# A change to a kernel

A Trainium2 kernel in raw Bass. Each change is traced through the code before it is run; then its result is given, and at the end why.

## The inputs

From the reference program:

~~~python
kernel_name = 'mk_audio_tower_d1_tok_audfeat768_r4_4eade9'
~~~

The reference program's inputs, by name, type and shape:

~~~text
x: float32 [128, 125, 192]
L0_tok_gamma: float32 [192]
L0_tok_beta: float32 [192]
L0_tok_w: float32 [192]
L0_tok_b: float32 [1]
L0_attn_w_qkv: float32 [192, 2304]
L0_attn_w_out: float32 [768, 192]
L0_attn_b_out: float32 [192]
L0_ffn_shared_gate: float32 [192, 384]
L0_ffn_shared_up: float32 [192, 384]
L0_ffn_shared_down: float32 [384, 192]
L0_ffn_routed_gate: float32 [3, 192, 384]
L0_ffn_routed_up: float32 [3, 192, 384]
L0_ffn_routed_down: float32 [3, 384, 192]
L0_ffn_router_w: float32 [192, 3]
L0_ffn_routing_bias: float32 [3]
~~~

## The kernel

This version passes the check below. Parts that the changes do not touch are left out, as marked.

~~~python
from contextlib import ExitStack
import concourse.bass as bass
from concourse import mybir
ALU = mybir.AluOpType
ACT = mybir.ActivationFunctionType
F32 = mybir.dt.float32
F32R = mybir.dt.float32r
F16 = mybir.dt.float16
I16 = mybir.dt.int16
U32 = mybir.dt.uint32
AX_X = mybir.AxisListType.X
LN_EPS = 1e-5
HEADS = 12
DH = 64
TOPK = 2
class Group:
    def __init__(self, reg, off=0):
        self.reg, self.off = reg, off
    def __add__(self, n):
        return Group(self.reg, self.off + n)
    def count(self, per, k):
        fixed = self.off * per + k
        return fixed if self.reg is None else self.reg * per + fixed
    def index(self):
        return self.count(1, 0)
def wait(eng, sem, g, per, k):
    v = g.count(per, k)
    if not isinstance(v, int) or v > 0:
        eng.wait_ge(sem, v)
def wait_apart(eng, sem, g, per, k, passed):
    wait(eng, sem, g, per, k)
    eng.sem_inc(passed, 1)
def audio_tower_kernel(nc, x, gamma, beta, tok_w, tok_b, w_qkv, w_out, b_out, sh_gate, sh_up, sh_down,
                       rt_gate, rt_up, rt_down, router_w, routing_bias, out):
    B, N, D = x.shape
    KEEP = int(N * 0.7)
    GB = 4
    NG = B // GB
    TOK = GB * KEEP
    NT = 3
    TT = TOK // NT
    D1 = 128
    D2 = D - D1
    INNER = HEADS * DH
    E = rt_gate.shape[0]
    NE = E + 1
    I = sh_gate.shape[1]
    IC = I // 128
    HC = NE * IC
    QK = 2 * INNER // 128
    OC = INNER // 128
    HU = GB
    UNITS = HEADS
    PH = HEADS // 2
    VH = INNER // 2
    NV = 2 * NT
    NPR = NV + QK
# ... lines 58 to 67 stand in the diff
    with ExitStack() as ctx:
        def sb(name, shape, dt=F32):
# ... lines 70 to 78 stand in the diff
        earlier = sb("earlier", [N, N])
        place = sb("place", [N, NP, TT], I16)
        gw = sb("gw", [128, D])
        token = sb("token", [N, GB], F16)
        bias_o = sb("bias_o", [128, D])
        bias_r = sb("bias_r", [128, E])
        score0 = sb("score0", [128, 2])
# ... lines 86 to 98 stand in the diff
        mask = sb("mask", [N, NP, TT], F16)
# ... lines 100 to 130 stand in the diff
        keep = sb("keep", [TT, NT, E])
        den = sb("den", [TT, NT, 2])
        rden = sb("rden", [TT, NT])
        cw = sb("cw", [TT, NT, E])
# ... lines 135 to 148 stand in the diff
        def bank(k, parts, cols):
            return ps[0:parts, k, 0:cols]
        def qk_chunk(n):
            c, k = divmod(n - NV, 2)
# ... lines 153 to 155 left out
        assert all(n < NV or qk_chunk(n) >= OC for n in DVE_OUT)
        def copied(eng, g, n):
# ... lines 158 to 168 stand in the diff
            def bcast(dst, src, done):
                sp.dma_start(dst, src.partition_broadcast(128)).then_inc(S[done], 16)
            def load_x(g):
                v = g.index()
                src = x[v * GB:v * GB + GB] if isinstance(v, int) else x[bass.ds(v * GB, GB), :, :]
# ... lines 174 to 200 stand in the diff
                for b, t in PAIRS:
                    lo, hi = max(b * KEEP, t * TT), min((b + 1) * KEEP, (t + 1) * TT)
                    sp.dma_start(v1[lo - b * KEEP:hi - b * KEEP, b, :],
                                 vt[lo - t * TT:hi - t * TT, t, :]).then_inc(S["ld_v"], 16)
# ... lines 205 to 208 left out
            sp.dma_start(score0[:, 1:2], tok_b.partition_broadcast(128)).then_inc(S["ld_const"], 16)
            load_piece(0)
# ... lines 211 to 231 stand in the diff
                    load_x(g + 2)
                if ffn:
                    store(g + -1)
                if nxt:
# ... lines 236 to 245 left out
        def _(pe):
            mm = nc.tensor.matmul
            def rank_rows(g):
                wait(pe, S["f_score"], g, 1, 1)
                wait(pe, S["h2s"], g + -2, 2, 2)
                for b in range(GB):
                    last = mm(ps[0:N, 3, b * N:(b + 1) * N], score[:, 2, b:b + 1].to_broadcast([N, N]),
                              ident[0:N, 0:N], start=True, stop=True, is_transpose=True)
                last.then_inc(S["f_bc"], 1)
            def select(g):
                wait(pe, S["f_mask"], g, GB, GB)
                for t in range(NT):
                    mine = [n for n, (b, u) in enumerate(PAIRS) if u == t]
                    for n in mine:
                        last = mm(ps[0:TT, 3, 4 * t:4 * t + 1], mask[:, n, :], token[:, PAIRS[n][0]:PAIRS[n][0] + 1],
                                  start=(n == mine[0]), stop=(n == mine[-1]))
                last.then_inc(S["f_sel"], 1)
            def to_features(banks, done):
                for k in range(3):
                    for t in range(NT):
                        last = mm(ps[:, banks[k], t * TT:(t + 1) * TT], xs[:, t, 128 * k:128 * (k + 1)].bitcast(F32),
# ... lines 267 to 274 left out
            def project(g, rows, experts):
                wait(pe, S["xev_a"], g, 2, 2)
                wait(pe, S["xev_d"], g, 1, 1)
                for n in range(NPR):
                    bk = GU0 + n % 4
                    if n < 4:
                        wait(pe, S["comb"], g + -2, CS, CS)
                    else:
                        m = n - 4
                        if m in DVE_OUT:
# ... lines 285 to 307 stand in the diff
                        rank_rows(rows)
                    if n == 12 and experts is not None:
# ... lines 310 to 312 left out
            def scores(g, k):
                copied(pe, g, NV + 2 * k + 1)
                if k == 0:
                    wait(pe, S["yev_d"], g + -1, 1, 1)
                    wait(pe, S["yev_a"], g + -1, 2, 2)
                else:
                    wait(pe, S["sexp"], g, HU * UNITS, 2 * HU * k)
                for b in range(GB):
                    for odd in range(2):
                        rows, cols = slice(DH * odd, DH * (odd + 1)), slice(KEEP * b, KEEP * (b + 1))
                        last = mm(ps[0:KEEP, odd, cols], qk[rows, k, cols], qk[rows, OC + k, cols], start=True, stop=True)
                last.then_inc(S["s_pe"], 1)
            def transpose_p(g, u):
                wait(pe, S["pnm"], g, UNITS, u + 1)
# ... lines 327 to 333 stand in the diff
                wait(pe, S["pte"], g, UNITS, 2 * k + 2)
                if k == 0:
# ... lines 336 to 340 left out
                for b in range(GB):
                    for odd in range(2):
                        u = 2 * k + odd
                        last = mm(ps[DH * odd:DH * (odd + 1), 3, b * KEEP:(b + 1) * KEEP], v1[:, b, DH * u:DH * (u + 1)],
                                  pT[:, odd, b, :], start=True, stop=True)
                last.then_inc(S["pv_pe"], 1)
            def gate_up(g, c, projected):
                if c == 0:
# ... lines 349 to 356 stand in the diff
                    wait(pe, S["hts"], g, HC, c - 1)
                e, ic = divmod(c, IC)
                for up in range(2):
                    if c < 2 and projected:
                        m = NPR - 1 - (NPR - 1 - 2 * c - up) % 4
# ... lines 362 to 385 stand in the diff
                wait(pe, S["oev_d"], g, OC // 2, OC // 2)
                if nxt:
                    wait(pe, S["xev_a"], g + 1, 2, 1)
# ... lines 389 to 395 stand in the diff
                        last = mm(dst, oT[:, c, TT * t:TT * (t + 1)], w_o[:, c, :], start=(c == 0), stop=(c == OC - 1))
                    if t >= NT - 2:
                        last.then_inc(S["wo_pe"], 1)
# ... lines 399 to 403 left out
            def step(g, ffn, nxt, nxt2, attn=True):
                for k in range(PH + 1):
                    if attn and 0 < k < PH:
                        scores(g, k)
                    if nxt and k == 0:
                        select(g + 1)
                    if attn and k >= 1:
# ... lines 411 to 426 stand in the diff
                if nxt:
                    project(g + 1, g + 2 if nxt2 else None, g)
                elif attn:
                    experts_to_features(g)
            pe.wait_ge(S["c_ident"], 2)
# ... lines 432 to 440 left out
            step(Group(None, NG - 2), True, True, False)
            step(Group(None, NG - 1), True, False, False)
            step(Group(None, NG), True, False, False, attn=False)
        @block.scalar
# ... lines 445 to 454 stand in the diff
                af(xs[:, :, 0:D], xn[:, :, :], ACT.Copy).then_inc(S["x_hi"], 1)
            def high_part_experts(g, nxt):
                wait(act, S["y_norm"], g, NT, NT)
                if nxt:
                    wait(act, S["xt_pe"], g + 1, 3, 3)
# ... lines 460 to 470 stand in the diff
                if n >= NV:
                    af(qk[:, qk_chunk(n), :], bank(GU0 + n % 4, 128, TOK), ACT.Copy,
                       scale=-SCALE if qk_chunk(n) < OC else 1.0).then_inc(S["prj_a"], 1)
                else:
                    t, f = divmod(n, 2)
# ... lines 476 to 485 stand in the diff
                if u >= 2:
                    wait(act, S["pv_pe"], g, PH, u // 2)
                af(pT[:, u % 2, :, :], bank(2, KEEP, HU * KEEP).rearrange("q (a n) -> q a n", a=HU),
# ... lines 489 to 497 stand in the diff
            def router_exp(g):
                wait(act, S["rz"], g, 1, 1)
                af(ez[:, :, :], z[:, :, :], ACT.Exp, scale=-1.0).then_inc(S["rexp"], 1)
            def step(g, ffn, nxt, nxt2, attn=True):
                for k in range(PH + 1):
# ... lines 503 to 512 left out
                    if ffn and k < PH:
                        tanh_gate(g + -1, 2 * k + 1)
                    if attn and k in (1, 3, 5):
# ... lines 516 to 526 stand in the diff
                    for n in ACT_OUT[0:5]:
                        projected(g + 1, n)
                if attn:
                    high_part_experts(g, nxt)
                if nxt:
                    for n in ACT_OUT[5:10]:
# ... lines 533 to 539 stand in the diff
                if attn:
                    router_exp(g)
            first = Group(None)
            centre(first)
            for k in range(NPQ):
                split_weights(k)
# ... lines 546 to 552 stand in the diff
            step(first + 1, True, True, True)
            with act.Fori(2, NG - 2) as i:
                step(Group(i), True, True, True)
            step(Group(None, NG - 2), True, True, False)
            step(Group(None, NG - 1), True, False, False)
            step(Group(None, NG), True, False, False, attn=False)
        @block.vector
        def _(dve):
# ... lines 561 to 569 stand in the diff
                    v.bn_stats(bst[:, b, :], xt[:, b, :]).then_inc(S["f_bn"], 1)
                wait(dve, S["f_bn"], g, GB, GB)
# ... lines 572 to 575 left out
                wait(dve, S["f_xc"], g, GB, 0)
                v.tensor_scalar(neg_mean[:, :], mv[:, :, 0], -1.0, None, ALU.mult).then_inc(S["f_negmu"], 1)
# ... lines 578 to 584 stand in the diff
                v.tensor_tensor(score[:, 1, :], score[:, 0, :], rstd[:, :], ALU.mult).then_inc(S["f_scale"], 1)
                wait(dve, S["f_scale"], g, 1, 1)
                v.tensor_scalar(score[:, 2, :], score[:, 1, :], score0[0:N, 0:1], None, ALU.add).then_inc(S["f_score"], 1)
# ... lines 588 to 597 left out
            def masks(g):
# ... lines 599 to 606 left out
                for b in range(GB):
                    mine = [n for n, (c, t) in enumerate(PAIRS) if c == b]
# ... lines 609 to 637 left out
            def normalise_tile(src, k, t):
                v.tensor_scalar(xn[:, t, :], src[:, t, :], lmv[:, t, 0:1], lrs[:, t:t + 1], ALU.subtract,
# ... lines 640 to 646 stand in the diff
                    v.tensor_copy(qk[:, qk_chunk(n), :], bank(GU0 + n % 4, 128, TOK)).then_inc(S["prj_d"], 1)
                else:
                    t, f = divmod(n, 2)
                    v.tensor_copy(vt[:, t, VH * f:VH * (f + 1)], bank(GU0 + n % 4, TT, VH)).then_inc(S["prj_d"], 1)
            def row_max(g, k):
                wait(dve, S["s_pe"], g, PH, k + 1)
                if k >= 2:
                    wait(dve, S["sexp"], g, HU * UNITS, 2 * HU * (k - 1))
                v.tensor_reduce(nmx[:, k % 2, :, :], ps[0:KEEP, 0:2, 0:HU * KEEP].rearrange("q o (a m) -> q o a m", a=HU),
                                AX_X, ALU.min).then_inc(S["snmx"], 1)
            def normalise_weights(g, u):
# ... lines 658 to 702 stand in the diff
                wait(dve, S["wo_pe"], g, 2, 1)
                v.tensor_tensor(h2[:, 0:2, :], ps[0:TT, 3, 0:2 * D].rearrange("q (t d) -> q t d", t=2), hb[:, 0:2, :],
                                ALU.add).then_inc(S["h2s"], 1)
                wait(dve, S["wo_pe"], g, 2, 2)
                v.tensor_tensor(h2[:, 2, :], ps[0:TT, 0, 0:D], hb[:, 2, :], ALU.add).then_inc(S["h2s"], 1)
                wait(dve, S["h2s"], g, 2, 2)
            def router_dots(g, t):
                if t == 0:
# ... lines 711 to 718 stand in the diff
                wait(dve, S["rdot"], g, E * NT, E * NT)
                v.tensor_tensor(z[:, :, :], z[:, :, :], bias_r[0:TT, :].unsqueeze(1).to_broadcast([TT, NT, E]),
                                ALU.add).then_inc(S["rz"], 1)
            def router_probs(g):
                wait(dve, S["rexp"], g, 1, 1)
                v.tensor_scalar(ez[:, :, :], ez[:, :, :], 1.0, None, ALU.add).then_inc(S["rone"], 1)
# ... lines 725 to 729 left out
            def step(g, ffn, nxt, nxt2, attn=True):
                for k in range(PH + 1):
# ... lines 732 to 743 left out
                    if ffn and k < PH:
                        gated(g + -1, 2 * k)
                    if attn and k in (3, 5):
                        out_features(g, k - 2)
                    if ffn and k < PH:
                        hidden(g + -1, 2 * k)
                    if k == (2 if attn else 0) and (g.reg is not None or g.off > 0):
                        router_share(g + -1)
                    if attn and k < PH:
                        normalise_weights(g, 2 * k + 1)
                    if nxt and k == 1:
                        wait(dve, S["ld_h"], g + 1, 16 * NT, 16 * NT)
                    if nxt and k in (1, 2, 3):
# ... lines 757 to 759 left out
                    if nxt and k == 4:
                        wait_to_normalise(g + 1, "x", "y", g + -1)
                        normalise_tile(h, "x", 0)
                        normalise_tile(h, "x", 1)
# ... lines 764 to 786 stand in the diff
                if nxt:
                    projected(g + 1, 3)
                if attn:
                    normalise(h2, g, "y", "x", g + 1 if nxt else g)
# ... lines 791 to 813 left out
            v.tensor_tensor(gw[:, :], gw[:, :], wrow[:, :], ALU.mult).then_inc(S["c_gw"], 1)
# ... lines 815 to 817 left out
            v.tensor_tensor(score0[:, 0:1], score0[:, 0:1], score0[:, 1:2], ALU.add).then_inc(S["c_s0"], 1)
# ... lines 819 to 823 left out
            dve.wait_ge(S["c_mask"], 2 + NP + 1)
# ... lines 825 to 828 left out
            kept_numbers(first)
            split_low(0)
# ... lines 831 to 838 stand in the diff
            ln_stats(h, first, "x")
            normalise(h, first, "x", "y", first + -1)
# ... lines 841 to 857 left out
        def _(pool):
# ... lines 859 to 903 left out
            def router_pick(g):
# ... lines 905 to 917 left out
                q.tensor_tensor(keep[:, :, 2], cmp[:, :, 1], cmp[:, :, 2], ALU.mult).then_inc(S["rcmp"], 1)
                wait_apart(pool, S["rcmp"], g, 4, 4, S["passed_p"])
                q.tensor_scalar(keep[:, :, :], keep[:, :, :], -1.0, 1.0, ALU.mult, ALU.add).then_inc(S["rkeep"], 1)
                wait(pool, S["rkeep"], g, 4, 1)
                q.tensor_tensor(keep[:, :, :], keep[:, :, :], pr[:, :, :], ALU.mult).then_inc(S["rkeep"], 1)
                wait(pool, S["rkeep"], g, 4, 2)
                q.tensor_tensor(den[:, :, 0], keep[:, :, 0], keep[:, :, 1], ALU.add).then_inc(S["rkeep"], 1)
                wait(pool, S["rkeep"], g, 4, 3)
                q.tensor_tensor(den[:, :, 1], den[:, :, 0], keep[:, :, 2], ALU.add).then_inc(S["rkeep"], 1)
# ... lines 927 to 955 stand in the diff
                    residual_bias(g + 1)
                if attn:
# ... lines 958 to 994 left out
~~~

## The check

Each version is built for the chip and then run in the instruction-level simulator with its race detector on. The run must end, and the outputs must be finite and agree with the reference within bounds. A version can fail by a data race, a semaphore race, a deadlock, NaN or inf, wrong values, a read of memory that it has not written, or a refusal by the build. The simulator fills memory that was never written with NaN and refuses most reads of bytes that still belong to an earlier tile.

## Change 1, to the kernel above

~~~diff
--- before.py
+++ after.py
@@ -58,10 +58,11 @@
     WC = 3 * INNER + NE * 2 * I
     PIECE = 768
     NPQ = 3 * INNER // PIECE
-    NPW = WC // PIECE
-    PIECES = [2, 0, 1] + list(range(NPQ, NPW))
+    PIECES = [2, 0, 1]
+    EP = [(e, k) for e in range(NE) for k in range(3)]
+    assert 2 * I == PIECE
     SCALE = DH ** -0.5
-    assert TOK % NT == 0 and TOK <= 512 and NE * IC == UNITS and 2 * I == PIECE and E == 3 and TOPK == 2
+    assert TOK % NT == 0 and TOK <= 512 and NE * IC == UNITS and E == 3 and TOPK == 2
     PAIRS = [(b, t) for b in range(GB) for t in range(NT)
              if b * KEEP < (t + 1) * TT and (b + 1) * KEEP > t * TT]
     NP = len(PAIRS)
@@ -70,9 +71,10 @@
             return ctx.enter_context(nc.sbuf_tensor(name, shape, dt))
         def sem(name):
             return ctx.enter_context(nc.semaphore(name))
-        w_hi = sb("w_hi", [128, 2, WC], F32R)
-        w_lo = sb("w_lo", [128, 2, WC], F32R)
-        w_down = sb("w_down", [128, NE, IC, D])
+        w_hi = sb("w_hi", [128, WC], F32R)
+        w_lo = sb("w_lo", [128, WC], F32R)
+        w_rest = sb("w_rest", [128, WC], F32R)
+        w_down = sb("w_down", [128, NE, IC, 2 * D], F32R)
         w_o = sb("w_o", [128, OC, D])
         w_router = sb("w_router", [128, E, D])
         ident = sb("ident", [128, 128])
@@ -86,13 +88,11 @@
         neg_half = sb("neg_half", [128, GB])
         eps = sb("eps", [128, GB])
         xt = sb("xt", [N, GB, D])
-        xc = sb("xc", [N, GB, D])
         bst = sb("bst", [N, GB, 6])
         mv = sb("mv", [N, GB, 2])
         rstd = sb("rstd", [N, GB])
         neg_mean = sb("neg_mean", [N, GB])
         score = sb("score", [N, 3, GB])
-        junk = sb("junk", [N, 2, N])
         rk = sb("rk", [N, 4, GB])
         row0 = sb("row0", [TT, NT])
         idx = sb("idx", [TT, NT], U32)
@@ -100,31 +100,36 @@
         h = sb("h", [TT, NT, D])
         hb = sb("hb", [TT, NT, D])
         h2 = sb("h2", [TT, NT, D])
-        acc = sb("acc", [TT, NT, D])
+        acc = sb("acc", [TT, NT, 2 * D])
         xn = sb("xn", [TT, NT, D])
         xs = sb("xs", [TT, NT, 3 * 128], F32R)
         lst = sb("lst", [TT, NT, 6])
         lmv = sb("lmv", [TT, NT, 2])
         lrs = sb("lrs", [TT, NT])
-        xT = sb("xT", [128, 3, TOK], F32R)
-        yT = sb("yT", [128, 3, TOK], F32R)
+        xT = sb("xT", [128, 4, TOK], F32R)
+        yT = sb("yT", [128, 4, TOK], F32R)
         qk = sb("qk", [128, QK, TOK])
         oT = qk[:, 0:OC, :]
         v1 = sb("v1", [KEEP, GB, INNER])
         vt = sb("vt", [TT, NT, INNER])
-        p = sb("p", [KEEP, 4, HU, KEEP])
+        p_v = sb("p", [128, 2 * HU * KEEP])
+        p = p_v[0:KEEP, :].rearrange("q (r a n) -> q r a n", r=2, a=HU)
+        rjunk = p_v[0:TT, 0:2 * D].rearrange("q (r d) -> q r d", r=2)
+        junk = p_v[0:N, 2 * D:2 * D + 2 * N].rearrange("q (r n) -> q r n", r=2)
         pT = sb("pT", [KEEP, 2, HU, KEEP])
         nmx = sb("nmx", [KEEP, 2, 2, HU])
         psum = sb("psum", [KEEP, 4, HU])
         rsum = sb("rsum", [KEEP, 4, HU])
-        hT = sb("hT", [128, HC, TOK])
-        th = sb("th", [128, 2, TOK])
-        stage = hT[:, :, :].rearrange("p c n -> p (c n)")[:, 0:4 * PIECE].rearrange(
-            "p (r a n) -> p r a n", r=2, a=2)
-        spare = hT[:, :, :].rearrange("p c n -> p (c n)")[:, 4 * PIECE:4 * PIECE + 2 * D]
+        h_hi = sb("h_hi", [128, HC, TOK], F32R)
+        h_lo = sb("h_lo", [128, HC, TOK], F32R)
+        th_v = sb("th", [128, 4 * I])
+        th = th_v[:, 0:4 * TOK].rearrange("p (r n) -> p r n", r=4)
+        stage = qk[:, :, :].rearrange("p c n -> p (c n)")[:, 0:4 * PIECE].rearrange("p (r a n) -> p r a n", r=2, a=2)
+        stage_e = th_v[:, :].rearrange("p (r n) -> p r n", r=2)
+        spare = qk[:, :, :].rearrange("p c n -> p (c n)")[:, 4 * PIECE:4 * PIECE + (2 + E) * D]
         wrow, brow = spare[:, 0:D], spare[:, D:2 * D]
+        rows_r = spare[0:TT, 2 * D:(2 + E) * D]
         z = sb("z", [TT, NT, E])
-        rjunk = sb("rjunk", [TT, E, D])
         ez = sb("ez", [TT, NT, E])
         pr = sb("pr", [TT, NT, E])
         cmp = sb("cmp", [TT, NT, 6])
@@ -135,14 +140,14 @@
         ps = ctx.enter_context(nc.psum_tensor("ps", [128, 8, 512], F32))
         GU0 = 4
         names = """ld_const ld_bias ld_w0 ld_w1 ld_x st_out ld_small
-            c_ident c_mask c_ones c_neg c_gw c_bw c_s0 c_rw w_his w_los_d w_los_p
+            c_ident c_mask c_neg c_gw c_bw c_s0 c_rw w_his w_los e_his e_los e_rows ld_e0 ld_e1
             f_bn f_aggr f_negmu f_eps f_rstd f_xc f_dot f_scale f_score f_bc f_rank f_rk f_mask
             f_sel f_row f_idx ld_h ld_v hbs
             x_bn x_aggr x_eps x_rstd x_norm x_hi x_lo
             y_bn y_aggr y_eps y_rstd y_norm y_hi y_lo
             xt_pe xev_a xev_d prj prj_a prj_d
             s_pe snmx sexp srec pnm t_pe pte pv_pe oev_a oev_d wo_pe h2s
-            yt_pe yev_a yev_d gate_pe up_pe tanhs silus hts dn_pe comb
+            yt_pe yev_a yev_d gate_pe up_pe tanhs silus hts h_his h_los dn_pe comb total
             passed_d passed_p passed_s
             rdot rz rexp rone rprob rcmp rkeep rden_s cws""".split()
         S = {n: sem("s_" + n) for n in names}
@@ -158,11 +163,15 @@
             d, a = sum(m <= n for m in DVE_OUT), sum(m <= n for m in ACT_OUT)
             wait(eng, S["prj_a"], g, len(ACT_OUT), a)
             wait(eng, S["prj_d"], g, len(DVE_OUT), d)
-        TERMS = [("lo", 0, 0), ("hi", 0, 2), ("lo", 1, 1), ("hi", 1, 1), ("hi", 0, 0)]
-        half = {"hi": w_hi, "lo": w_lo}
-        CS = 4 * NT
-        def tile_and_pair(n):
-            return [(0, 0), (1, 0), (0, 1), (1, 1), (2, 0), (2, 1)][n]
+        TERMS = [(w_lo, 0), (w_hi, 3), (w_rest, 2), (w_rest, 1), (w_hi, 0)]
+        CS = NE * NT
+        def stage_of_rows(m):
+            return stage_e[:, m % 2, :].rearrange("p (a n) -> p a n", a=2)
+        def stage_of_down(m):
+            return stage_e[:, m % 2, 0:IC * D].rearrange("p (c d) -> p c d", c=IC)
+        def columns(m):
+            e, k = EP[m]
+            return slice(3 * INNER + (2 * e + k) * I, 3 * INNER + (2 * e + k + 1) * I)
         block = ctx.enter_context(nc.Block())
         @block.sync
         def _(sp):
@@ -174,27 +183,30 @@
                 sp.dma_start(xt[:, :, :], src.rearrange("b n d -> n b d")).then_inc(S["ld_x"], 16)
             def load_piece(k):
                 if k >= 2:
-                    if k - 2 < NPQ:
-                        sp.wait_ge(S["w_los_d"], k - 1)
-                    else:
-                        sp.wait_ge(S["w_los_p"], k - 1 - NPQ)
-                if k < NPQ:
-                    c = PIECES[k]
-                    parts = [(w_qkv[:, PIECE * c:PIECE * (c + 1)], 0, PIECE)]
+                    sp.wait_ge(S["w_los"], k - 1)
+                w = w_qkv[:, PIECE * PIECES[k]:PIECE * (PIECES[k] + 1)]
+                sp.dma_start(stage[:, k % 2, 0, :], w[0:D1, :]).then_inc(S[f"ld_w{k % 2}"], 16)
+                sp.dma_start(stage[0:D2, k % 2, 1, :], w[D1:D, :]).then_inc(S[f"ld_w{k % 2}"], 16)
+                sp.dma_start(stage[D2:2 * D2, k % 2, 1, :], w[D1:D, :]).then_inc(S[f"ld_w{k % 2}"], 16)
+            def load_experts_piece(m):
+                if m >= 2:
+                    sp.wait_ge(S["e_los"], m - 1)
+                e, k = EP[m]
+                if k == 2:
+                    w = sh_down if e == 0 else rt_down[e - 1]
+                    sp.dma_start(stage_of_down(m), w.rearrange("(c p) d -> p c d", p=128)).then_inc(S[f"ld_e{m % 2}"], 16)
                 else:
-                    e = k - NPQ
-                    gt, up = (sh_gate, sh_up) if e == 0 else (rt_gate[e - 1], rt_up[e - 1])
-                    parts = [(gt, 0, I), (up, I, 2 * I)]
-                for w, a, b in parts:
-                    sp.dma_start(stage[:, k % 2, 0, a:b], w[0:D1, :]).then_inc(S[f"ld_w{k % 2}"], 16)
-                    sp.dma_start(stage[0:D2, k % 2, 1, a:b], w[D1:D, :]).then_inc(S[f"ld_w{k % 2}"], 16)
-                    sp.dma_start(stage[D2:2 * D2, k % 2, 1, a:b], w[D1:D, :]).then_inc(S[f"ld_w{k % 2}"], 16)
+                    w = (sh_gate, sh_up)[k] if e == 0 else (rt_gate, rt_up)[k][e - 1]
+                    st = stage_of_rows(m)
+                    sp.dma_start(st[:, 0, :], w[0:D1, :]).then_inc(S[f"ld_e{m % 2}"], 16)
+                    sp.dma_start(st[0:D2, 1, :], w[D1:D, :]).then_inc(S[f"ld_e{m % 2}"], 16)
+                    sp.dma_start(st[D2:2 * D2, 1, :], w[D1:D, :]).then_inc(S[f"ld_e{m % 2}"], 16)
             def store(g):
-                wait_apart(sp, S["comb"], g, CS, CS, S["passed_s"])
+                wait_apart(sp, S["total"], g, 1, 1, S["passed_s"])
                 v = g.index()
                 flat = out.rearrange("b k d -> (b k) d")
                 dst = flat[v * TOK:(v + 1) * TOK] if isinstance(v, int) else flat[bass.ds(v * TOK, TOK), :]
-                sp.dma_start(dst.rearrange("(t q) d -> q t d", t=NT), acc[:, :, :]).then_inc(S["st_out"], 16)
+                sp.dma_start(dst.rearrange("(t q) d -> q t d", t=NT), acc[:, :, 0:D]).then_inc(S["st_out"], 16)
             def align_v(g):
                 wait_apart(sp, S["prj_a"], g, len(ACT_OUT), sum(n < NV for n in ACT_OUT), S["passed_s"])
                 wait_apart(sp, S["prj_d"], g, len(DVE_OUT), sum(n < NV for n in DVE_OUT), S["passed_s"])
@@ -211,21 +223,18 @@
             load_piece(1)
             bcast(bias_o[:, :], b_out, "ld_bias")
             bcast(bias_r[:, :], routing_bias, "ld_bias")
-            sp.dma_start(rjunk[:, :, :].rearrange("q e d -> q (e d)"),
+            sp.dma_start(rows_r,
                          router_w.rearrange("d e -> (d e)").partition_broadcast(TT)).then_inc(S["ld_bias"], 16)
             for k in range(2, NPQ):
                 load_piece(k)
             sp.dma_start(w_o[:, :, :], w_out.rearrange("(c p) d -> p c d", p=128)).then_inc(S["ld_small"], 16)
-            sp.dma_start(w_down[:, 0, :, :], sh_down.rearrange("(c p) d -> p c d", p=128)).then_inc(S["ld_small"], 16)
-            for e in range(E):
-                sp.dma_start(w_down[:, e + 1, :, :],
-                             rt_down[e].rearrange("(c p) d -> p c d", p=128)).then_inc(S["ld_small"], 16)
             sp.wait_ge(S["f_dot"], GB)
             load_x(Group(None, 1))
-            for k in range(NPQ, NPW):
-                if k == NPQ + 2:
-                    align_v(Group(None))
-                load_piece(k)
+            load_experts_piece(0)
+            load_experts_piece(1)
+            align_v(Group(None))
+            for m in range(2, len(EP)):
+                load_experts_piece(m)
             def step(g, ffn, nxt, nxt2):
                 if nxt2:
                     wait_apart(sp, S["f_dot"], g + 1, GB, GB, S["passed_s"])
@@ -285,23 +294,22 @@
                             wait(pe, S["prj_d"], g, len(DVE_OUT), DVE_OUT.index(m) + 1)
                         else:
                             wait(pe, S["prj_a"], g, len(ACT_OUT), ACT_OUT.index(m) + 1)
-                    if g.reg is None and g.off == 0 and n in (0, NV, NV + 1):
-                        k = 1 if n == 0 else 2 + n - NV
+                    if g.reg is None and g.off == 0 and n in (0, NV):
+                        k = 1 if n == 0 else NPQ
                         pe.wait_ge(S["w_his"], k)
-                        pe.wait_ge(S["w_los_d"], k)
+                        pe.wait_ge(S["w_los"], k)
                     if n >= NV:
                         c = qk_chunk(n)
                         dst = bank(bk, 128, TOK)
                     else:
                         t, f = divmod(n, 2)
                         dst = bank(bk, TT, VH)
-                    for k, (hl, wc, xk) in enumerate(TERMS):
-                        w = half[hl]
+                    for k, (w, xk) in enumerate(TERMS):
                         if n >= NV:
-                            last = mm(dst, w[:, wc, 128 * c:128 * (c + 1)], xT[:, xk, :], start=(k == 0), stop=(k == 4))
+                            last = mm(dst, w[:, 128 * c:128 * (c + 1)], xT[:, xk, :], start=(k == 0), stop=(k == 4))
                         else:
                             c0 = 2 * INNER + VH * f
-                            last = mm(dst, xT[:, xk, TT * t:TT * (t + 1)], w[:, wc, c0:c0 + VH],
+                            last = mm(dst, xT[:, xk, TT * t:TT * (t + 1)], w[:, c0:c0 + VH],
                                       start=(k == 0), stop=(k == 4))
                     last.then_inc(S["prj"], 1)
                     if n == 5 and rows is not None:
@@ -327,7 +335,7 @@
                 if u > 0:
                     wait(pe, S["pte"], g, UNITS, u)
                 for b in range(GB):
-                    last = mm(ps[0:KEEP, 2, b * KEEP:(b + 1) * KEEP], p[:, u % 4, b, :], ident[0:KEEP, 0:KEEP],
+                    last = mm(ps[0:KEEP, 2, b * KEEP:(b + 1) * KEEP], p[:, u % 2, b, :], ident[0:KEEP, 0:KEEP],
                               start=True, stop=True, is_transpose=True)
                 last.then_inc(S["t_pe"], 1)
             def weigh_v(g, k, ranked=False):
@@ -349,8 +357,8 @@
                     wait(pe, S["yev_a"], g, 2, 2)
                     wait(pe, S["yev_d"], g, 1, 1)
                     if g.reg is None and g.off == 0:
-                        pe.wait_ge(S["w_his"], NPW)
-                        pe.wait_ge(S["w_los_p"], NPW - NPQ)
+                        pe.wait_ge(S["e_his"], len(EP))
+                        pe.wait_ge(S["e_los"], len(EP))
                 if c == 0 and not projected:
                     wait(pe, S["comb"], g, CS, 0)
                 if c >= 2:
@@ -362,24 +370,23 @@
                         copied(pe, g + 1, m)
                     dst = bank(GU0 + 2 * (c % 2) + up, 128, TOK)
                     c0 = 3 * INNER + e * 2 * I + up * I + 128 * ic
-                    for k, (hl, wc, xk) in enumerate(TERMS):
-                        last = mm(dst, half[hl][:, wc, c0:c0 + 128], yT[:, xk, :], start=(k == 0), stop=(k == 4))
+                    for k, (w, xk) in enumerate(TERMS):
+                        last = mm(dst, w[:, c0:c0 + 128], yT[:, xk, :], start=(k == 0), stop=(k == 4))
                     last.then_inc(S["up_pe" if up else "gate_pe"], 1)
             def down(g, n):
-                t, pair = tile_and_pair(n)
-                if n == 0:
-                    wait(pe, S["hts"], g, HC, HC - 1)
-                    if g.reg is None and g.off == 0:
-                        pe.wait_ge(S["ld_small"], 16 * (1 + NE))
-                if n == 2:
-                    wait(pe, S["hts"], g, HC, HC)
+                e, t = divmod(n, NT)
+                if n in (0, 2):
+                    wait(pe, S["hts"], g, HC, HC - 1 + n // 2)
+                if t == 0:
+                    wait(pe, S["h_los"], g, HC, IC * (e + 1))
                 if n >= 4:
-                    wait(pe, S["comb"], g, CS, 2 * (n - 3))
-                for e in range(2):
-                    for c in range(IC):
-                        ex = 2 * pair + e
-                        last = mm(ps[0:TT, GU0 + n % 4, D * e:D * (e + 1)], hT[:, ex * IC + c, TT * t:TT * (t + 1)],
-                                  w_down[:, ex, c, :], start=(c == 0), stop=(c == IC - 1))
+                    wait(pe, S["comb"], g, CS, n - 3)
+                dst = ps[0:TT, GU0 + n % 4, 0:2 * D]
+                order = [(h_hi, 0), (h_lo, 0), (h_lo, 1), (h_hi, 1), (h_lo, 2), (h_hi, 2)]
+                for k, (hs, c) in enumerate(order):
+                    cols = 2 * D if hs is h_hi else 256
+                    last = mm(dst[:, 0:cols], hs[:, e * IC + c, TT * t:TT * (t + 1)], w_down[:, e, c, 0:cols],
+                              start=(k == 0), stop=(k == 5))
                 last.then_inc(S["dn_pe"], 1)
             def project_out(g, nxt):
                 wait(pe, S["oev_a"], g, OC // 2, OC // 2)
@@ -389,7 +396,7 @@
                 else:
                     wait(pe, S["sexp"], g, HU * UNITS, HU * UNITS)
                 if g.reg is None and g.off == 0:
-                    pe.wait_ge(S["ld_small"], 16 * (1 + NE))
+                    pe.wait_ge(S["ld_small"], 16)
                 for t in range(NT):
                     dst = ps[0:TT, 3, t * D:(t + 1) * D] if t < NT - 1 else ps[0:TT, 0, 0:D]
                     for c in range(OC):
@@ -411,16 +418,20 @@
                         transpose_p(g, 2 * k - 2)
                     if ffn:
                         gate_up(g + -1, 2 * k, attn) if k < PH else down(g + -1, 0)
+                        if k == PH:
+                            down(g + -1, 1)
                     if attn and k >= 1:
                         transpose_p(g, 2 * k - 1)
                     if ffn:
-                        gate_up(g + -1, 2 * k + 1, attn) if k < PH else down(g + -1, 1)
+                        gate_up(g + -1, 2 * k + 1, attn) if k < PH else down(g + -1, 2)
+                        if k == PH:
+                            down(g + -1, 3)
                     if attn and k >= 1:
                         weigh_v(g, k - 1, nxt)
                 if nxt:
                     tokens_to_features(g + 1)
                 if ffn:
-                    for n in range(2, 2 * NT):
+                    for n in range(4, CS):
                         down(g + -1, n)
                 if attn:
                     project_out(g, nxt)
@@ -445,10 +456,18 @@
         def _(act):
             af = nc.scalar.activation
             def split_weights(k):
-                loads = sum(3 if m < NPQ else 6 for m in range(k % 2, k + 1, 2))
-                act.wait_ge(S[f"ld_w{k % 2}"], 16 * loads)
-                c = PIECES[k]
-                af(w_hi[:, :, PIECE * c:PIECE * (c + 1)], stage[:, k % 2, :, :], ACT.Copy).then_inc(S["w_his"], 1)
+                act.wait_ge(S[f"ld_w{k % 2}"], 16 * 3 * (k // 2 + 1))
+                cols = slice(PIECE * PIECES[k], PIECE * (PIECES[k] + 1))
+                af(w_hi[:, cols], stage[:, k % 2, 0, :], ACT.Copy)
+                af(w_rest[:, cols], stage[:, k % 2, 1, :], ACT.Copy).then_inc(S["w_his"], 1)
+            def split_experts(m):
+                act.wait_ge(S[f"ld_e{m % 2}"], 16 * sum(1 if EP[i][1] == 2 else 3 for i in range(m % 2, m + 1, 2)))
+                e, k = EP[m]
+                if k == 2:
+                    af(w_down[:, e, :, 0:D], stage_of_down(m), ACT.Copy).then_inc(S["e_his"], 1)
+                else:
+                    af(w_hi[:, columns(m)], stage_of_rows(m)[:, 0, :], ACT.Copy)
+                    af(w_rest[:, columns(m)], stage_of_rows(m)[:, 1, :], ACT.Copy).then_inc(S["e_his"], 1)
             def high_part_tokens(g):
                 wait(act, S["x_norm"], g, NT, NT)
                 wait(act, S["yt_pe"], g + -1, 3, 0)
@@ -460,11 +479,10 @@
                 af(xs[:, :, 0:D], xn[:, :, :], ACT.Copy).then_inc(S["y_hi"], 1)
             def centre(g):
                 wait(act, S["f_negmu"], g, 1, 1)
-                wait(act, S["f_dot"], g, GB, 0)
                 for b in range(GB):
-                    af(xc[:, b, :], xt[:, b, :], ACT.Identity, bias=neg_mean[:, b:b + 1]).then_inc(S["f_xc"], 1)
+                    af(xt[:, b, :], xt[:, b, :], ACT.Identity, bias=neg_mean[:, b:b + 1]).then_inc(S["f_xc"], 1)
             def features(dst, k, bk, src, g, done):
-                wait(act, src, g, 3, k + 1)
+                wait(act, src, g, 3, 1 if k == 0 else 3)
                 af(dst[:, k, :], bank(bk, 128, TOK), ACT.Copy).then_inc(done, 1)
             def projected(g, n):
                 wait(act, S["prj"], g, NPR, n + 1)
@@ -476,10 +494,10 @@
                     af(vt[:, t, VH * f:VH * (f + 1)], bank(GU0 + n % 4, TT, VH), ACT.Copy).then_inc(S["prj_a"], 1)
             def exponentials(g, u):
                 wait(act, S["snmx"], g, PH, u // 2 + 1)
-                if u >= 4:
-                    wait(act, S["t_pe"], g, UNITS, u - 3)
+                if u >= 2:
+                    wait(act, S["t_pe"], g, UNITS, u - 1)
                 for b in range(GB):
-                    af(p[:, u % 4, b, :], ps[0:KEEP, u % 2, b * KEEP:(b + 1) * KEEP], ACT.Exp, scale=-1.0,
+                    af(p[:, u % 2, b, :], ps[0:KEEP, u % 2, b * KEEP:(b + 1) * KEEP], ACT.Exp, scale=-1.0,
                        bias=nmx[:, u // 2 % 2, u % 2, b:b + 1], accum_out=psum[:, u % 4, b:b + 1]).then_inc(S["sexp"], 1)
             def copy_pT(g, u):
                 wait(act, S["t_pe"], g, UNITS, u + 1)
@@ -489,9 +507,9 @@
                    ACT.Copy).then_inc(S["pte"], 1)
             def tanh_gate(g, c):
                 wait(act, S["gate_pe"], g, HC, c + 1)
-                if c >= 2:
-                    wait(act, S["hts"], g, HC, c - 1)
-                af(th[:, c % 2, :], bank(GU0 + 2 * (c % 2), 128, TOK), ACT.Tanh, scale=0.5).then_inc(S["tanhs"], 1)
+                if c >= 4:
+                    wait(act, S["h_los"], g, HC, c - 3)
+                af(th[:, c % 4, :], bank(GU0 + 2 * (c % 2), 128, TOK), ACT.Tanh, scale=0.5).then_inc(S["tanhs"], 1)
             def out_features(g, c):
                 wait(act, S["pv_pe"], g, PH, c + 1)
                 af(oT[:, c, :], bank(3, 128, TOK), ACT.Copy).then_inc(S["oev_a"], 1)
@@ -516,11 +534,12 @@
                         out_features(g, k - 1)
                     if nxt and k == 5:
                         high_part_tokens(g + 1)
-                    if not ffn and k in (0, 1, 3, 5):
-                        split_weights(NPQ + (k + 1) // 2)
+                    if not ffn and k < PH:
+                        split_experts(2 * k)
+                        split_experts(2 * k + 1)
                 if nxt:
                     features(xT, 0, 0, S["xt_pe"], g + 1, S["xev_a"])
-                    features(xT, 2, 2, S["xt_pe"], g + 1, S["xev_a"])
+                    features(xT, 3, 2, S["xt_pe"], g + 1, S["xev_a"])
                 if nxt2:
                     centre(g + 2)
                 if nxt:
@@ -533,7 +552,7 @@
                         projected(g + 1, n)
                 if attn:
                     features(yT, 0, 0, S["yt_pe"], g, S["yev_a"])
-                    features(yT, 2, 1, S["yt_pe"], g, S["yev_a"])
+                    features(yT, 3, 1, S["yt_pe"], g, S["yev_a"])
                 if nxt:
                     for n in ACT_OUT[10:]:
                         projected(g + 1, n)
@@ -546,7 +565,7 @@
             high_part_tokens(first)
             centre(first + 1)
             features(xT, 0, 0, S["xt_pe"], first, S["xev_a"])
-            features(xT, 2, 2, S["xt_pe"], first, S["xev_a"])
+            features(xT, 3, 2, S["xt_pe"], first, S["xev_a"])
             for n in ACT_OUT:
                 projected(first, n)
             step(first, False, True, True)
@@ -561,9 +580,10 @@
             v = nc.vector
             def split_low(k):
                 dve.wait_ge(S["w_his"], k + 1)
-                c = PIECES[k]
-                v.tensor_tensor(w_lo[:, :, PIECE * c:PIECE * (c + 1)], stage[:, k % 2, :, :],
-                                w_hi[:, :, PIECE * c:PIECE * (c + 1)].bitcast(F32), ALU.subtract).then_inc(S["w_los_d"], 1)
+                cols = slice(PIECE * PIECES[k], PIECE * (PIECES[k] + 1))
+                v.tensor_tensor(w_lo[:, cols], stage[:, k % 2, 0, :], w_hi[:, cols].bitcast(F32), ALU.subtract)
+                v.tensor_tensor(w_rest[D2:2 * D2, cols], stage[D2:2 * D2, k % 2, 1, :],
+                                w_rest[D2:2 * D2, cols].bitcast(F32), ALU.subtract).then_inc(S["w_los"], 1)
             def score_stats(g):
                 wait(dve, S["ld_x"], g, 16, 16)
                 for b in range(GB):
@@ -578,7 +598,7 @@
             def score_dots(g):
                 for b in range(GB):
                     wait(dve, S["f_xc"], g, GB, b + 1)
-                    v.tensor_tensor_reduce(out=xc[:, b, :], in0=xc[:, b, :], in1=gw[0:N, :], scale=1.0, scalar=0.0,
+                    v.tensor_tensor_reduce(out=xt[:, b, :], in0=xt[:, b, :], in1=gw[0:N, :], scale=1.0, scalar=0.0,
                                            op0=ALU.mult, op1=ALU.add, accum_out=score[:, 0, b:b + 1]).then_inc(S["f_dot"], 1)
                 wait(dve, S["f_dot"], g, GB, GB)
                 wait(dve, S["f_rstd"], g, 1, 1)
@@ -640,7 +660,11 @@
                                 ALU.mult).then_inc(S[k + "_norm"], 1)
             def features(dst, bk, src, g, done):
                 wait(dve, src, g, 3, 2)
-                v.tensor_copy(dst[:, 1, :], bank(bk, 128, TOK)).then_inc(done, 1)
+                for part in range(2):
+                    for to in range(2):
+                        last = v.tensor_copy(dst[D2 * to:D2 * (to + 1), 1 + part, :],
+                                             ps[D2 * part:D2 * (part + 1), bk, 0:TOK])
+                last.then_inc(done, 1)
             def projected(g, n):
                 wait(dve, S["prj"], g, NPR, n + 1)
                 if n >= NV:
@@ -658,45 +682,37 @@
                 wait(dve, S["sexp"], g, HU * UNITS, HU * (u + 1))
                 v.reciprocal(rsum[:, u % 4, :], psum[:, u % 4, :]).then_inc(S["srec"], 1)
                 wait(dve, S["srec"], g, UNITS, u + 1)
-                v.tensor_tensor(p[:, u % 4, :, :], p[:, u % 4, :, :],
+                v.tensor_tensor(p[:, u % 2, :, :], p[:, u % 2, :, :],
                                 rsum[:, u % 4, :].unsqueeze(2).to_broadcast([KEEP, HU, KEEP]),
                                 ALU.mult).then_inc(S["pnm"], 1)
             def gated(g, c):
                 wait(dve, S["tanhs"], g, HC, c + 1)
-                t = th[:, c % 2, :]
+                t = th[:, c % 4, :]
                 v.scalar_tensor_tensor(out=t, in0=t, scalar=1.0, in1=bank(GU0 + 2 * (c % 2), 128, TOK), op0=ALU.add,
                                        op1=ALU.mult).then_inc(S["silus"], 1)
             def hidden(g, c):
                 wait(dve, S["silus"], g, HC, c + 1)
                 wait(dve, S["up_pe"], g, HC, c + 1)
-                v.scalar_tensor_tensor(out=hT[:, c, :], in0=th[:, c % 2, :], scalar=0.5,
+                v.scalar_tensor_tensor(out=th[:, c % 4, :], in0=th[:, c % 4, :], scalar=0.5,
                                        in1=bank(GU0 + 2 * (c % 2) + 1, 128, TOK),
                                        op0=ALU.mult, op1=ALU.mult).then_inc(S["hts"], 1)
             def out_features(g, c):
                 wait(dve, S["pv_pe"], g, PH, c + 1)
                 v.tensor_copy(oT[:, c, :], bank(3, 128, TOK)).then_inc(S["oev_d"], 1)
             def combine(g, n):
-                t, pair = tile_and_pair(n)
+                e, t = divmod(n, NT)
                 if n == 0:
                     wait(dve, S["cws"], g, 1, 1)
                     wait(dve, S["st_out"], g, 16, 0)
-                wait(dve, S["dn_pe"], g, 2 * NT, n + 1)
-                bk = ps[0:TT, GU0 + n % 4, :]
+                wait(dve, S["dn_pe"], g, CS, n + 1)
+                bk = ps[0:TT, GU0 + n % 4, 0:2 * D]
                 a = acc[:, t, :]
-                def mine(k):
-                    wait(dve, S["comb"], g, CS, k)
-                before = [i for i in range(n) if tile_and_pair(i)[0] == t]
-                if pair == 0:
-                    v.tensor_tensor(a, bk[:, 0:D], h2[:, t, :], ALU.add).then_inc(S["comb"], 1)
-                    mine(2 * n + 1)
-                    v.scalar_tensor_tensor(out=a, in0=bk[:, D:2 * D], scalar=cw[:, t, 0:1], in1=a, op0=ALU.mult,
-                                           op1=ALU.add).then_inc(S["comb"], 1)
+                if e == 0:
+                    v.tensor_tensor(a[:, 0:D], bk[:, 0:D], h2[:, t, :], ALU.add)
+                    v.tensor_copy(a[:, D:2 * D], bk[:, D:2 * D]).then_inc(S["comb"], 1)
                 else:
-                    mine(2 * before[0] + 2)
-                    v.scalar_tensor_tensor(out=a, in0=bk[:, 0:D], scalar=cw[:, t, 1:2], in1=a, op0=ALU.mult,
-                                           op1=ALU.add).then_inc(S["comb"], 1)
-                    mine(2 * n + 1)
-                    v.scalar_tensor_tensor(out=a, in0=bk[:, D:2 * D], scalar=cw[:, t, 2:3], in1=a, op0=ALU.mult,
+                    wait(dve, S["comb"], g, CS, n - NT + 1)
+                    v.scalar_tensor_tensor(out=a, in0=bk, scalar=cw[:, t, e - 1:e], in1=a, op0=ALU.mult,
                                            op1=ALU.add).then_inc(S["comb"], 1)
             def residual(g):
                 wait(dve, S["hbs"], g, 1, 1)
@@ -711,8 +727,8 @@
                     wait(dve, S["y_norm"], g, NT, NT)
                 for e in range(E):
                     n = t * E + e
-                    wait(dve, S["rdot"], g, E * NT, n - E + 1)
-                    v.tensor_tensor_reduce(out=rjunk[:, e, :], in0=xn[:, t, :], in1=w_router[0:TT, e, :], scale=1.0,
+                    wait(dve, S["rdot"], g, E * NT, n - 1)
+                    v.tensor_tensor_reduce(out=rjunk[:, n % 2, :], in0=xn[:, t, :], in1=w_router[0:TT, e, :], scale=1.0,
                                            scalar=0.0, op0=ALU.mult, op1=ALU.add,
                                            accum_out=z[:, t, e:e + 1]).then_inc(S["rdot"], 1)
             def router_logits(g):
@@ -764,23 +780,25 @@
                     if nxt and k == 5:
                         normalise_tile(h, "x", 2)
                 if ffn:
-                    combine(g + -1, 0)
+                    for n in range(4):
+                        combine(g + -1, n)
                 if attn:
                     out_features(g, OC - 1)
+                if nxt:
+                    features(xT, 1, S["xt_pe"], g + 1, S["xev_d"])
                 if ffn:
-                    combine(g + -1, 1)
-                if nxt:
-                    features(xT, 1, S["xt_pe"], g + 1, S["xev_d"])
+                    for n in range(4, 7):
+                        combine(g + -1, n)
                 if nxt2:
                     score_stats(g + 2)
                 if ffn:
-                    combine(g + -1, 2)
-                    combine(g + -1, 3)
+                    for n in range(7, 10):
+                        combine(g + -1, n)
                 if nxt2:
                     score_dots(g + 2)
                 if ffn:
-                    combine(g + -1, 4)
-                    combine(g + -1, 5)
+                    for n in range(10, CS):
+                        combine(g + -1, n)
                 if attn:
                     residual(g)
                     ln_stats(h2, g, "y")
@@ -831,8 +849,8 @@
             split_low(1)
             dve.wait_ge(S["ld_bias"], 48)
             for e in range(E):
-                v.tensor_copy(w_router[0:TT, e, :], rjunk[:, :, :].rearrange("q e d -> q (e d)")
-                              .rearrange("q (d e) -> q d e", e=E)[:, :, e]).then_inc(S["c_rw"], 1)
+                v.tensor_copy(w_router[0:TT, e, :],
+                              rows_r.rearrange("q (d e) -> q d e", e=E)[:, :, e]).then_inc(S["c_rw"], 1)
             dve.wait_ge(S["c_rw"], E)
             split_low(2)
             dve.wait_ge(S["ld_h"], 16 * NT)
@@ -927,29 +945,57 @@
                 wait(pool, S["rden_s"], g, 1, 1)
                 q.tensor_tensor(cw[:, :, :], keep[:, :, :], rden[:, :].unsqueeze(2).to_broadcast([TT, NT, E]),
                                 ALU.mult).then_inc(S["cws"], 1)
-            def split_low(k):
-                pool.wait_ge(S["w_his"], k + 1)
-                c = PIECES[k]
-                q.tensor_tensor(w_lo[:, :, PIECE * c:PIECE * (c + 1)], stage[:, k % 2, :, :],
-                                w_hi[:, :, PIECE * c:PIECE * (c + 1)].bitcast(F32), ALU.subtract).then_inc(S["w_los_p"], 1)
+            def split_low(m):
+                pool.wait_ge(S["e_his"], m + 1)
+                e, k = EP[m]
+                if k == 2:
+                    q.tensor_tensor(w_down[:, e, :, D:2 * D], stage_of_down(m), w_down[:, e, :, 0:D].bitcast(F32),
+                                    ALU.subtract).then_inc(S["e_los"], 1)
+                else:
+                    cols = columns(m)
+                    q.tensor_tensor(w_lo[:, cols], stage_of_rows(m)[:, 0, :], w_hi[:, cols].bitcast(F32),
+                                    ALU.subtract).then_inc(S["e_rows"], 1)
+                    pool.wait_ge(S["e_rows"], 2 * e + k + 1)
+                    q.tensor_tensor(w_rest[D2:2 * D2, cols], stage_of_rows(m)[D2:2 * D2, 1, :],
+                                    w_rest[D2:2 * D2, cols].bitcast(F32), ALU.subtract).then_inc(S["e_los"], 1)
+                    pool.wait_ge(S["e_los"], m + 1)
+            def hidden_parts(g, c):
+                wait_apart(pool, S["hts"], g, HC, c + 1, S["passed_p"])
+                q.tensor_copy(h_hi[:, c, :], th[:, c % 4, :]).then_inc(S["h_his"], 1)
+                wait(pool, S["h_his"], g, HC, c + 1)
+                q.tensor_tensor(h_lo[:, c, :], th[:, c % 4, :], h_hi[:, c, :].bitcast(F32),
+                                ALU.subtract).then_inc(S["h_los"], 1)
+            def total(g):
+                wait(pool, S["comb"], g, CS, CS)
+                q.tensor_tensor(acc[:, :, 0:D], acc[:, :, 0:D], acc[:, :, D:2 * D], ALU.add).then_inc(S["total"], 1)
             def step(g, ffn, nxt, nxt2, attn=True):
                 if nxt:
                     gather(g + 1)
                 if ffn:
+                    for c in range(3):
+                        hidden_parts(g + -1, c)
                     router_pick(g + -1)
+                    for c in range(3, 7):
+                        hidden_parts(g + -1, c)
                 else:
-                    split_low(NPQ)
-                    split_low(NPQ + 1)
+                    for m in range(8):
+                        split_low(m)
                 if nxt:
                     ln_rstd(g + 1, "x")
-                if not ffn:
-                    split_low(NPQ + 2)
+                if ffn:
+                    for c in range(7, HC - 1):
+                        hidden_parts(g + -1, c)
+                else:
+                    for m in range(8, len(EP)):
+                        split_low(m)
                 if nxt:
                     low_part(g + 1, "x")
-                if not ffn:
-                    split_low(NPQ + 3)
+                if ffn:
+                    hidden_parts(g + -1, HC - 1)
                 if nxt2:
                     score_rstd(g + 2)
+                if ffn:
+                    total(g + -1)
                 if attn:
                     ln_rstd(g, "y")
                 if nxt:
~~~

### Trace

1. The diff, hunk by hunk.
   - Constants: `PIECES` shrinks to three entries; `EP` lists 12 expert pieces; `CS = NE * NT` = 12.
   - SBUF: `w_hi`, `w_lo`, `w_rest` are [128, WC]. `w_down` and `acc` double. `xc` goes. `xT`/`yT` get 4 planes. `p` has 2 slots, shared with `rjunk` and `junk`. `hT` becomes `h_hi`/`h_lo`. `th` has 4 slots, shared with `stage_e`. `stage`, `wrow`, `brow` and `rows_r` move into `qk`.
   - Semaphores: `w_los`, `e_*`, `ld_e*`, `h_his`, `h_los`, `total` are added; `c_ones`, `w_los_d`, `w_los_p` go.
   - SP: expert loading; the store waits on `total`.
   - PE: new `TERMS`; `down` in banks 4..7 with n = 0..11.
   - ACT: `split_experts`, in-place `centre`, `p` and `th` rings.
   - DVE: four-copy `features`, new `combine`, `split_low` in two operations.
   - Pool: `split_low`, `hidden_parts`, `total`.

2. Shapes. `2 * I == PIECE` gives I = 384, IC = 3, HC = 12, with INNER = 768, QK = 12, WC = 2304 + 3072 = 5376. The duplicated tail rows `D2:2 * D2` fill 128 partitions, so D = 192, D2 = 64. `spare` ends at 3072 + 5*192 = 4032 = 12*336, so TOK = 336, KEEP = 84, TT = 112 and N near 120 fit. `p_v` has 672 columns and `junk` ends at 384 + 240 = 624. `th` needs 4*336 = 1344 of 1536. All views fit.

3. Is there space? Bytes per partition:
   - weights 64512, `w_down` 18432, `w_o` 4608, `w_router` 2304: 89856;
   - `ident`, `earlier`, `place`, `gw`, `token`, the biases (NP = 6): 3892, giving 93748;
   - `xt` 3072, three `h` tiles 6912, `acc` 4608, `xn` 2304, `xs` 4608, `xT`+`yT` 10752: 126004;
   - `qk` 16128, `v1` 12288, `vt` 9216, `p`+`pT` 5376: 169012;
   - `h_hi`+`h_lo` 32256, `th` 6144, `mask` 1344: 208756;
   - the small tiles, about 924: 209680.
   The Trainium skill's SBUF page gives about 208 KiB usable, 212992 bytes. About 3300 remain, more than rounding of the small tiles could use.

4. `TERMS`. The chunk-1 transpose holds the hi tail on partitions 0..63 and the lo tail on 64..127, as the old pairs `("lo",1,1)`, `("hi",1,1)` need. The new `features` copies part 0 to both halves of plane 1 and part 1 to both halves of plane 2. `w_rest` holds hi of the tail weights, then its remainder. Planes 1 and 2 each meet hi plus lo weights; `(w_hi, 3)` takes the low head from ACT's `features(xT, 3, 2, ...)`. The sum is complete. Start partitions 0 and 64 are quadrant starts.

5. Does `stage` in `qk` collide? `qk` is first written after PE's n = NV, behind `pe.wait_ge(S["w_los"], k)` with k = 3. DVE issues `split_low(2)` after `dve.wait_ge(S["c_rw"], E)`, so `rows_r` has been read; `wrow`/`brow` feed `c_gw` and `score0`, earlier in DVE's setup. V chunks write `vt`, not `qk`. Closed for the printed lines.

6. Increments only on the last of several operations. ACT writes `w_hi` without one and `w_rest` with `w_his`; DVE does likewise in `split_low`, `features` and `combine`. The Trainium skill calls the ScalarE and VectorE queues strict FIFO, and the first operation's data is read only after the second's completion. It warns against same-engine reads without a semaphore; `combine` for e >= 1 waits `comb` at n - 2, the tile's preceding visit. On Pool, where program order does not order the cores, `e_rows` is waited before the second subtraction and `h_his` before `h_lo` reads `h_hi`.

7. Expert loading. Piece m reuses slot m % 2 after `e_los` >= m - 1, so piece m - 2 is finished. The `ld_e` totals are 3 or 1 DMAs a piece, waited in full, and the next same-slot load cannot increment before that split. Piece 2 is slot 0: three plus one DMAs, 64. Piece 11 follows `e_los` 10. ACT splits two pieces per k, 12 in all. Pool runs 0..7, then `ln_rstd`, then 8..11: piece 7 is split by ACT at k = 3 and DVE needs `x_rstd` at k = 4, so no cycle shows. Pieces 10 and 11 follow ACT's `high_part_tokens`, which needs DVE's k = 5 normalisation only.

8. The `th` ring. Tanh c waits `h_los` >= c - 3: c = 4 needs 1, c = 7 needs 4, c = 11 needs 8. Pool does parts 0..2, then `router_pick`, which needs DVE's `router_share` at k = 2. DVE reaches that after `hidden(4)`, whose tanh needs only `h_los` 1. Tanh 7 can wait for it. Parts 7..10 follow `ln_rstd(g + 1, "x")`, fed by k = 1..3. Part 11 follows `low_part`; only `down` n = 9 needs `h_los` 12. The next group's tanh 0 waits `gate_pe`, issued after that `down`, so slots and `h_hi`/`h_lo` are free. The first tanh follows PE's `e_los` 12, which frees `stage_e`.

9. `down` and `combine`. n = 0 and 1 use banks 4, 5 after `hts` 11, when chunk 10 has been read; n = 2 and 3 use banks 6, 7 after `hts` 12. From n = 4, `comb` >= n - 3 frees the bank. DVE does combines 0..3 before `out_features(g, OC - 1)`; PE's downs 0..3 need no `comb`, so there is no cycle. Each chain starts on 384 columns and ends on 384; the 256-column `h_lo` terms cover all hi columns plus 64 remainder columns, which adds only a tiny correct term. `total` adds the halves after `comb` 12, `store` waits `total`, and the next group's first combine waits `st_out`.

10. `xt` in place. `centre` waits `f_negmu`, behind all `f_bn` reads; `score_dots` waits `f_xc`; SP reloads after `f_dot`. Closed.

11. The two-slot `p` ring. Exponential u waits `t_pe` >= u - 1, so transpose u - 2 has read the slot. Exponential 2k + 1 needs transpose 2k - 1, which waits for ACT's `copy_pT` of 2k - 2. The ACT order there is in left-out lines; a cycle appears only if both exponentials precede that copy. No printed line shows that.

12. `rjunk` and `junk` inside `p`. `router_dots` n uses slot n % 2 after `rdot` >= n - 1, so n - 2 is done; `router_logits` waits for all nine. DVE has passed `pv_pe` 6 in `out_features`, so PE has read every `p`. The next exponential waits `snmx`, from a `row_max` issued after the dots. The rank's use of `junk` stands in left-out lines; PE's `rank_rows` sits in `project`, at the end of the step, which agrees with the same ordering.

13. Weighing. No printed line shows a fault. The riskiest new access is the exponential overwriting a two-slot `p`; `wait(act, S["t_pe"], g, UNITS, u - 1)` closes the overwrite. What remains is the unseen ACT order and the unseen position of the rank, a deadlock or a race if either is unfavourable. The forecast is a pass.

Verdict before the run: it passes the check (chance of passing: 69 in 100).

### Result

The version failed with a data race.

~~~text
RaceCondition: Serialization hazard (Pool instruction with Q7 core 4 reading SBUF partitions 64-79 then Pool instruction with Q7 core 0 reading SBUF partitions 64-79): the earlier instruction completes at semaphore $137 >= 96 and engine Pool has only waited for $137 >= 48 when the current instruction issues; two Q7 cores both reading, or both writing, the same 16 SBUF partitions at the same time can corrupt data and hang the Pool engine (seen on trn2 hardware). Make the Pool engine wait for the earlier instruction's completion before it issues the current one.
Earlier instruction:
I-6269 :  PL DMACopy out=[dt.float32@h_set+384:[[576, 116], [1, 192]]] in=[dt.float32@in_x_dram_set:[[192, 16000], [1, 192]], dt.uint32@idx_set+2:[[3, 116], [1, 1]], R[Pool_last_index_6267]] queue=qPoolDynamic mode=Copy oob_is_err=True cce_op=AluOpType.bypass single_packet=False ant_dge_precooked=False  update:S[s_ld_h]+=16
Current instruction:
I-6273 :  PL TensorTensor wait:S[s_e_rows]>=1 out=[dt.float32r@w_rest_set+346368:[[5376, 64], [1, 384]]] in=[dt.float32@th_set+98688:[[1536, 64], [1, 384]], dt.float32@w_rest_set+346368:[[5376, 64], [1, 384]]] op=AluOpType.subtract  update:S[s_e_los]++1
~~~

## Trying a fix

The message pairs two Pool instructions. The earlier is the gather for group 1, whose indices on partitions 64-79 are read by core 4; it completes at `ld_h` 96, and Pool has waited for 48. The current one is the second subtraction of `split_low` for m = 0: offset 98688 = 64*1536 + 384 and 346368 = 64*5376 + 2304, so it starts at partition 64 and core 0 serves partitions 64-79. Its `e_rows` wait covers the first subtraction, not the gather. The operands `D2:2 * D2` set this off. A repair must keep one core per partition block. Waiting for `ld_h` would cover this gather alone; starting at partition 0 covers every pair. ACT can leave zero in rows 0..63, so stage minus zero, rounded on writing, is the high part there. No other printed Pool operand starts above 0.

~~~diff
--- before.py
+++ after.py
@@ -468,5 +468,7 @@
                 else:
                     af(w_hi[:, columns(m)], stage_of_rows(m)[:, 0, :], ACT.Copy)
-                    af(w_rest[:, columns(m)], stage_of_rows(m)[:, 1, :], ACT.Copy).then_inc(S["e_his"], 1)
+                    af(w_rest[0:D2, columns(m)], stage_of_rows(m)[0:D2, 1, :], ACT.Copy, scale=0.0)
+                    af(w_rest[D2:2 * D2, columns(m)], stage_of_rows(m)[D2:2 * D2, 1, :],
+                       ACT.Copy).then_inc(S["e_his"], 1)
             def high_part_tokens(g):
                 wait(act, S["x_norm"], g, NT, NT)
@@ -957,6 +959,6 @@
                                     ALU.subtract).then_inc(S["e_rows"], 1)
                     pool.wait_ge(S["e_rows"], 2 * e + k + 1)
-                    q.tensor_tensor(w_rest[D2:2 * D2, cols], stage_of_rows(m)[D2:2 * D2, 1, :],
-                                    w_rest[D2:2 * D2, cols].bitcast(F32), ALU.subtract).then_inc(S["e_los"], 1)
+                    q.tensor_tensor(w_rest[:, cols], stage_of_rows(m)[:, 1, :],
+                                    w_rest[:, cols].bitcast(F32), ALU.subtract).then_inc(S["e_los"], 1)
                     pool.wait_ge(S["e_los"], m + 1)
             def hidden_parts(g, c):
~~~

Every printed Pool operand now starts at partition 0, so core 4 serves partitions 64-79 in the gather and in both subtractions. The counts of `e_his`, `e_rows` and `e_los` stay, no space is added, and ACT's writes precede the `e_his` increment. Rows 0..63 of `w_rest` now depend on Pool's rounding to F32R, as `h_hi` already does. The main risk is a second fault the first one hid: the unseen order around the `p` ring, or `junk` inside `p`. Chance of passing: 66 in 100.

The patched version deadlocked.

~~~text
DeadlockException: Deadlock detected!
simulate(): machine quiescent with 43 timeline(s) still parked — deadlock:
  core 0 I-216: parked on SemWait { wait: SyncWait { sync_type: semaphore, id: 184, ant_name: Some("s_total"), wait_mode: sem_ge_imm, wait_value: Some(32), wait_reg: None }, receive_overhead_ns: 0 }
  core 0 I-3140: parked on DeviceAcquire { device: Engine { engine: PE, component: WAIT_STAGE }, role: OTHER, parts: DeviceParts { mask: 65535, mode: 0 } }
  core 0 I-3140: parked on SemWait { wait: SyncWait { sync_type: semaphore, id: 179, ant_name: Some("s_hts"), wait_mode: sem_ge_imm, wait_value: Some(374), wait_reg: None }, receive_overhead_ns: 29 }
  core 0 I-3141: parked on DeviceAcquire { device: Engine { engine: PE, component: WAIT_STAGE }, role: OTHER, parts: DeviceParts { mask: 65535, mode: 0 } }
[cut]
~~~

### A second try, on top of the first

The first fault is gone: the run now stops at a deadlock it hid. The message is cut. PE in I-3140 waits for `hts` 374 = 31*12 + 2, which is `gate_up` c = 3 of group 31, so only `hidden` 0 has counted; SP waits for `total` 32. This is the last step, with `attn=False`. There DVE's test `k == (2 if attn else 0)` issues `router_share` straight after `hidden` 0. The share needs `router_pick`, likely through `rkeep`, and Pool now runs `hidden_parts` 0..2 first, needing `hts` 3. DVE and Pool wait for each other. Step 8 of the trace recounted only k = 2. A repair must put the share behind `hidden` 2; k = 2 in every step does this, as in the steps already passed, and leaves Pool's order alone.

~~~diff
--- before.py
+++ after.py
@@ -766,5 +766,5 @@
                     if ffn and k < PH:
                         hidden(g + -1, 2 * k)
-                    if k == (2 if attn else 0) and (g.reg is not None or g.off > 0):
+                    if k == 2 and (g.reg is not None or g.off > 0):
                         router_share(g + -1)
                     if attn and k < PH:
~~~

At k = 2 DVE has issued `hidden` 4, so `hts` 3 is reached and Pool finishes parts 0..2 and enters `router_pick`. Tanh 4 needs only `h_los` 1, and later tanhs wait for parts that Pool runs after the pick. `combine` needs `cws` only after the loop. No count changes. The risk is the left-out position of `router_probs`, which likely already precedes k = 2, and final values outside the bounds. Chance of passing: 83 in 100.

The patched version passed the check.

The run confirms that both faults are gone; the patched version was not run on a chip. The first patch keeps every printed Pool operand at partition 0, at the cost of one more ACT operation for each gate or up piece, and also makes rows 0..63 in Pool's subtraction. The second adds no wait and puts the last step's `router_share` two passes later. Together they cure the faults.

The first try's "A repair must keep one core per partition block" is too strict: the message itself asks for a wait, and waiting for `ld_h` 96 before the subtraction would also order the reported pair. The second try's "must put the share behind `hidden` 2" is too strict as well: running `router_pick` before `hidden_parts` when `attn=False` should also mend the deadlock, though it was not run. That the share needs `router_pick` rests on left-out lines and is inferred, and the printed part of the message names neither DVE nor Pool; the pass after moving only the share supports it. The last forecast's "later tanhs wait for parts that Pool runs after the pick" is false for tanhs 5 and 6, which need `h_los` 2 and 3, counted before the pick; tanh 7 is the first.

## Why change 1 failed

The deciding rule comes from the message: two Q7 cores may not both read, or both write, the same 16 partitions at once. The old Pool `split_low` took whole 128-partition operands starting at 0, which kept each core on its own partitions. A chip could be harmed: the message cites corruption and hangs seen on trn2.

The second fault follows another rule: each engine issues its waits in program order, so two engines deadlock when each waits for work that the other issues later. Before the change Pool ran no `hidden_parts` ahead of `router_pick`, so an early share was harmless.

The trace in hindsight. Step 6 was incomplete. It treated Pool only as a question of data written and then read, and never asked which core serves `[D2:2 * D2]`. Neither step 1 nor step 7, which begins Pool's order at piece 0, traced `gather(g + 1)` as Pool's preceding work. The printed `[D2:2 * D2]`, with D2 = 64 from step 2, and the lack of any `ld_h` wait printed between `gather(g + 1)` and `split_low` showed the risk.

Step 8 checked `router_share` only in the steps with attention and missed the last one, where the printed `else 0` moves the call ahead of the `hidden` that Pool's third part needs. The second run stopped there.

Step 2 took 336, a lower bound, as TOK. The message prints 116 rows, so TT = 116, TOK = 348, KEEP = 87; the views still fit. Step 3's spare space falls by about 2400 bytes to under 1 KiB; the build accepted it.

Step 13 was therefore wrong that no printed line shows a fault and that only the ACT order and the place of the rank remained open. The patched version changes neither of those two and passes.

To carry over. When a change gives a GPSIMD compute instruction an operand whose start partition differs from that of other Pool work on the same partitions, recount which core reads and which core writes which 16 partitions, and check that a wait or an explicit drain on Pool covers every earlier Pool instruction, indirect DMAs included, that reads them where the new one reads, or writes them where the new one writes, through another core. When it puts new waits ahead of old work on an engine, recount the order in every kind of step, the last one included.
